# A change to a kernel

A Trainium2 kernel in Tile for eight cores. Each change is traced through the code before it is run; then its result is given, and at the end why.

## The inputs

From the reference program:

~~~python
kernel_name = 'mk_vit_tower_d1_tok_img2048_r4_c12fca'
~~~

The reference program's inputs, by name, type and shape, before any split over the cores:

~~~text
x: bfloat16 [8, 256, 64, 2]
L0_tok_log_dt: bfloat16 [256]
L0_tok_B_ri: bfloat16 [256, 64, 2]
L0_tok_inv_A_real: bfloat16 [256, 64]
L0_tok_A_imag: bfloat16 [256, 64]
L0_attn_w_in: bfloat16 [2048, 512]
L0_attn_w_param: bfloat16 [2064, 512]
L0_attn_w_out: bfloat16 [512, 1024]
L0_ffn_Wr: bfloat16 [32, 512]
L0_ffn_br: bfloat16 [32]
L0_ffn_W1: bfloat16 [32, 256, 512]
L0_ffn_W2: bfloat16 [32, 512, 256]
L0_ffn_Ws1: bfloat16 [512, 512]
L0_ffn_Ws2: bfloat16 [512, 512]
~~~

## The kernel

This version passes the check below.

~~~python
import concourse.bass as bass
import concourse.tile as tile
from concourse import mybir
from concourse.masks import make_identity
from concourse.kernels.custom_comms.mesh import tile_mesh_allgather_device, tile_mesh_alltoall_device
BF = mybir.dt.bfloat16
F32 = mybir.dt.float32
AF = mybir.ActivationFunctionType
ALU = mybir.AluOpType
GROUPS = [list(range(8))]
CORES = ("core_a", "core_b", "hbm")
CT_ = 128
def input_shard_spec():
    return {
        "x": (None, CORES, None, None),
        "L0_tok_log_dt": (CORES,),
        "L0_tok_B_ri": (CORES, None, None),
        "L0_tok_inv_A_real": (CORES, None),
        "L0_tok_A_imag": (CORES, None),
        "L0_ffn_W1": (CORES, None, None),
        "L0_ffn_W2": (CORES, None, None),
    }
def kernel(tc, ins, outs):
    nc = tc.nc
    out = outs[0]
    V, G, S, T = nc.vector, nc.gpsimd, nc.scalar, nc.tensor
    S.preload_act_table_set("natural_log_exp_and_others")
    from contextlib import ExitStack
    with ExitStack() as es:
        cst = es.enter_context(tc.sbuf_pool(name="cst", bufs=1))
        wts = es.enter_context(tc.sbuf_pool(name="wts", bufs=1))
        act = es.enter_context(tc.sbuf_pool(name="act", bufs=1))
        lp = es.enter_context(tc.sbuf_pool(name="lp", bufs=1))
        xgp = es.enter_context(tc.sbuf_pool(name="xgp", bufs=2))
        drp = es.enter_context(tc.tile_pool(name="drp", bufs=2, space=bass.MemoryType.DRAM))
        rlp = es.enter_context(tc.sbuf_pool(name="rlp", bufs=8))
        eatt = ExitStack()
        atw = eatt.enter_context(tc.sbuf_pool(name="atw", bufs=1))
        cx = act.tile([128, 2, 128], BF, name="cx")
        nar = act.tile([16, 2, 64], BF, name="nar")
        nai = act.tile([16, 2, 64], BF, name="nai")
        nb = act.tile([16, 2, 64, 2], BF, name="nb")
        ldt = act.tile([128, 16], BF, name="ldt")
        brb = cst.tile([128, 32], BF, name="brb")
        for a in range(2):
            nc.sync.dma_start(cx[:, a, :], ins["x"][:, a * 16:(a + 1) * 16].rearrange("c h n r -> c h (n r)"))
        nc.gpsimd.dma_start(nai[:], ins["L0_tok_A_imag"].rearrange("(a h) n -> h a n", a=2))
        nc.scalar.dma_start(nar[:], ins["L0_tok_inv_A_real"].rearrange("(a h) n -> h a n", a=2))
        nc.scalar.dma_start(nb[:], ins["L0_tok_B_ri"].rearrange("(a h) n r -> h a n r", a=2))
        for a in range(2):
            nc.gpsimd.dma_start(ldt[a * 64:(a + 1) * 64, :],
                                ins["L0_tok_log_dt"][a * 16:(a + 1) * 16].unsqueeze(0).to_broadcast([64, 16]))
        nc.scalar.dma_start(brb[:], ins["L0_ffn_br"][:].unsqueeze(0).to_broadcast([128, 32]))
        w_inT = atw.tile([128, 4, 2048], BF, name="w_inT")
        wbc = atw.tile([128, 4, 2, 1024], BF, name="wbc")
        wdt = atw.tile([128, 4, 16], BF, name="wdt")
        w_outT = atw.tile([128, 8, 512], BF, name="w_outT")
        wrT = wts.tile([128, 4, 32], BF, name="wrT")
        w1T = wts.tile([128, 4, 1024], BF, name="w1T")
        w2T = wts.tile([128, 2, 2048], BF, name="w2T")
        ws1T = wts.tile([128, 4, 512], BF, name="ws1T")
        ws2T = wts.tile([128, 4, 512], BF, name="ws2T")
        ident = cst.tile([128, 128], BF, name="ident")
        make_identity(nc, ident[:])
        identf = cst.tile([16, 16], F32, name="identf")
        V.tensor_copy(identf[:], ident[:16, :16])
        epsb = cst.tile([128, 1], F32, name="epsb")
        V.memset(epsb[:], 1.0e-5)
        onesd = cst.tile([128, 128], BF, name="onesd")
        V.memset(onesd[:], 1.0 / 512.0)
        selS = cst.tile([72, 8], BF, name="selS")
        V.memset(selS[:], 0.0)
        for k in range(3):
            V.tensor_copy(selS[32 * k:32 * k + 8, :], ident[32 * k:32 * k + 8, 32 * k:32 * k + 8])
        cmask = cst.tile([128, 2, 64], BF, name="cmask")
        V.memset(cmask[:], 0.0)
        for par in range(2):
            rows = slice(64 * par, 64 * par + 64)
            G.affine_select(out=cmask[rows], in_=cmask[rows], pattern=[[1, 2], [2, 64]], compare_op=ALU.is_ge,
                            fill=1.0e30, base=-par, channel_multiplier=-2)
        hT = act.tile([128, 8, 4, 32], BF, name="hT")
        PE, PL = mybir.EngineType.PE, mybir.EngineType.Pool
        with tc.sbuf_pool(name="tk", bufs=1) as tk, tc.psum_pool(name="tkp", bufs=1) as tkp, \
                tc.manual_schedule(engines={PL}):
            w_parT = tk.tile([128, 4, 2064], BF, name="w_parT")
            nc.sync.dma_start_transpose(w_parT[:], ins["L0_attn_w_param"][:, :])
            nc.sync.dma_start_transpose(w_inT[:], ins["L0_attn_w_in"][:, :])
            pT = tkp.tile([128, 320], BF, name="pT")
            for i, src in enumerate((nar[:].rearrange("h a n -> h (a n)"), nai[:].rearrange("h a n -> h (a n)"),
                                     nb[:, :, :, 0].rearrange("h a n -> h (a n)"),
                                     nb[:, :, :, 1].rearrange("h a n -> h (a n)"))):
                T.transpose(pT[:, i * 16:(i + 1) * 16], src, ident[:16, :16])
            cxv = cx[:].rearrange("p a (n r) -> p (a n) r", r=2)
            for r in range(2):
                T.transpose(pT[:, 64 + 128 * r:192 + 128 * r], cxv[:, :, r], ident[:])
            prm = tk.tile([128, 4, 16], F32, name="prm")
            V.tensor_copy(prm[:].rearrange("p a h -> p (a h)"), pT[:, 0:64])
            dt = tk.tile([128, 16], F32, name="dt")
            ex = tk.tile([128, 16], F32, name="ex")
            S.activation(dt[:], ldt[:], AF.Exp)
            S.activation(ex[:], prm[:, 0, :], AF.Exp)
            cc = tk.tile([128, 2, 8, 16], BF, name="cc")
            cn = tk.tile([128, 2, 8, 16], BF, name="cn")
            S.copy(cc[:, 0].rearrange("p c h -> p (c h)"), pT[:, 64:192])
            S.mul(cc[:, 1].rearrange("p c h -> p (c h)"), pT[:, 192:320], -1.0)
            S.mul(cn[:, 0].rearrange("p c h -> p (c h)"), pT[:, 192:320], -1.0)
            S.mul(cn[:, 1].rearrange("p c h -> p (c h)"), pT[:, 64:192], -1.0)
            def t16(n):
                return tk.tile([128, 16], F32, name=n)
            u, v, u2, v2, p_, pp, den, rr, q_ = (t16(n) for n in ("u", "v", "u2", "v2", "p_", "pp", "den", "rr", "q_"))
            stt = V.scalar_tensor_tensor
            stt(u[:], ex[:], -0.5, dt[:], op0=ALU.mult, op1=ALU.mult)
            stt(v[:], prm[:, 1, :], 0.5, dt[:], op0=ALU.mult, op1=ALU.mult)
            V.tensor_mul(v2[:], v[:], v[:])
            V.tensor_scalar(p_[:], u[:], -1.0, 1.0, op0=ALU.mult, op1=ALU.add)
            V.tensor_mul(pp[:], p_[:], p_[:])
            V.tensor_add(den[:], pp[:], v2[:])
            V.reciprocal(rr[:], den[:])
            V.tensor_mul(u2[:], u[:], u[:])
            V.tensor_add(q_[:], u2[:], v2[:])
            V.tensor_scalar(q_[:], q_[:], -1.0, 1.0, op0=ALU.mult, op1=ALU.add)
            DP = [tk.tile([128, 2, 16], F32, name="dp%d" % k) for k in range(9)]
            V.tensor_mul(DP[0][:, 0, :], q_[:], rr[:])
            stt(DP[0][:, 1, :], v[:], 2.0, rr[:], op0=ALU.mult, op1=ALU.mult)
            for k in range(1, 9):
                sq = tk.tile([128, 2, 16], F32, name="sq%d" % k)
                P = DP[k - 1]
                V.tensor_mul(sq[:], P[:], P[:])
                stt(DP[k][:, 1, :], P[:, 0, :], 2.0, P[:, 1, :], op0=ALU.mult, op1=ALU.mult)
                V.tensor_sub(DP[k][:, 0, :], sq[:, 0, :], sq[:, 1, :])
            sw, psw, vsw, ga, gb_ = (t16(n) for n in ("sw", "psw", "vsw", "ga", "gb_"))
            GP = tk.tile([128, 2, 4, 16], F32, name="GP")
            stt(sw[:], dt[:], 2.0, rr[:], op0=ALU.mult, op1=ALU.mult)
            G.tensor_mul(psw[:], p_[:], sw[:])
            G.tensor_mul(vsw[:], v[:], sw[:])
            G.tensor_mul(ga[:], prm[:, 2, :], psw[:])
            G.tensor_mul(gb_[:], prm[:, 3, :], vsw[:])
            G.tensor_sub(GP[:, 0, 0, :], ga[:], gb_[:])
            G.tensor_mul(ga[:], prm[:, 2, :], vsw[:])
            G.tensor_mul(gb_[:], prm[:, 3, :], psw[:])
            G.tensor_add(GP[:, 1, 0, :], ga[:], gb_[:])
            QF = tk.tile([128, 2, 16, 16], F32, name="QF")
            QB = tk.tile([128, 2, 128, 16], BF, name="QB")
            V.memset(QF[:, 0, 0, :], 1.0)
            V.memset(QF[:, 1, 0, :], 0.0)
            for k in range(7):
                m = 1 << k
                big = m >= 32
                Q, dty = (QB, BF) if big else (QF, F32)
                if big:
                    d = tk.tile([128, 2, 16], BF, name="db%d" % k)
                    V.tensor_copy(d[:], DP[k][:])
                else:
                    d = DP[k]
                if m == 16:
                    V.tensor_copy(QB[:, :, 0:16, :], QF[:])
                out_ = QF if m < 16 else QB
                t1 = tk.tile([128, 2, m, 16], dty, name="qa%d" % k)
                t2 = tk.tile([128, 2, m, 16], dty, name="qb%d" % k)
                dre = d[:, 0, :].unsqueeze(1).unsqueeze(1).to_broadcast([128, 2, m, 16])
                dim = d[:, 1, :].unsqueeze(1).to_broadcast([128, m, 16])
                V.tensor_mul(t1[:], Q[:, :, 0:m, :], dre)
                V.tensor_mul(t2[:, 0, :, :], Q[:, 1, 0:m, :], dim)
                V.tensor_mul(t2[:, 1, :, :], Q[:, 0, 0:m, :], dim)
                V.tensor_sub(out_[:, 0, m:2 * m, :], t1[:, 0], t2[:, 0])
                V.tensor_add(out_[:, 1, m:2 * m, :], t1[:, 1], t2[:, 1])
            for i in range(2):
                m = 1 << i
                d = DP[7 + i]
                g1 = tk.tile([128, 2, m, 16], F32, name="g1%d" % i)
                g2 = tk.tile([128, 2, m, 16], F32, name="g2%d" % i)
                G.tensor_mul(g1[:], GP[:, :, 0:m, :], d[:, 0, :].unsqueeze(1).unsqueeze(1).to_broadcast([128, 2, m, 16]))
                G.tensor_mul(g2[:, 0], GP[:, 1, 0:m, :], d[:, 1, :].unsqueeze(1).to_broadcast([128, m, 16]))
                G.tensor_mul(g2[:, 1], GP[:, 0, 0:m, :], d[:, 1, :].unsqueeze(1).to_broadcast([128, m, 16]))
                G.tensor_sub(GP[:, 0, m:2 * m, :], g1[:, 0], g2[:, 0])
                G.tensor_add(GP[:, 1, m:2 * m, :], g1[:, 1], g2[:, 1])
            GN = tk.tile([128, 2, 4, 16], BF, name="GN")
            G.tensor_copy(GN[:], GP[:])
            CP = tk.tile([128, 2, 4, 8, 16], BF, name="CP")
            c1 = tk.tile([128, 2, 4, 8, 16], BF, name="c1")
            c2 = tk.tile([128, 2, 4, 8, 16], BF, name="c2")
            for r in range(2):
                G.tensor_mul(c1[:, r], GN[:, 0].unsqueeze(2).to_broadcast([128, 4, 8, 16]),
                             cc[:, r].unsqueeze(1).to_broadcast([128, 4, 8, 16]))
                G.tensor_mul(c2[:, r], GN[:, 1].unsqueeze(2).to_broadcast([128, 4, 8, 16]),
                             cn[:, r].unsqueeze(1).to_broadcast([128, 4, 8, 16]))
            G.tensor_add(CP[:], c1[:], c2[:])
            for k in range(4):
                wv = w_parT[:, k, :].rearrange("p (h j) -> p h j", j=129)
                for b in range(2):
                    S.copy(wbc[:, k, b, :].rearrange("p (h d) -> p h d", d=64), wv[:, :, 1 + 64 * b:65 + 64 * b])
                S.copy(wdt[:, k, :], wv[:, :, 0])
            send1 = tk.tile([128, 8, 4, 32], BF, name="send1")
            pks = [tkp.tile([128, 16, 4, 8], F32, name="pk%d" % hh) for hh in range(2)]
            for h in range(16):
                for r in range(2):
                    for hh in range(2):
                        rows = slice(hh * 64, hh * 64 + 64)
                        T.matmul(pks[hh][:, h, :, :], QB[rows, r, :, h], CP[rows, r, :, :, h], start=(r == 0), stop=(r == 1))
            for hh in range(2):
                (V.tensor_copy if hh == 0 else S.copy)(
                    send1[:, :, :, hh * 16:(hh + 1) * 16].rearrange("p c a h -> p c a h"),
                    pks[hh][:].rearrange("p h a c -> p c a h"))
            tile_mesh_alltoall_device(tc, hT[:].rearrange("p r a h -> p r (a h)"),
                                      send1[:].rearrange("p c a h -> p c (a h)"), replica_groups=GROUPS)
        nc.sync.dma_start_transpose(w_outT[:], ins["L0_attn_w_out"][:, :])
        nc.sync.dma_start_transpose(wrT[:], ins["L0_ffn_Wr"][:, :])
        nc.sync.dma_start_transpose(ws1T[:], ins["L0_ffn_Ws1"][:, :])
        nc.sync.dma_start_transpose(w1T[:], ins["L0_ffn_W1"].rearrange("e m d -> (e m) d"))
        nc.sync.dma_start_transpose(w2T[:], ins["L0_ffn_W2"].rearrange("e d m -> (e d) m"))
        nc.sync.dma_start_transpose(ws2T[:], ins["L0_ffn_Ws2"][:, :])
        h2b = act.tile([128, 4, 256], BF, name="h2b")
        hs = act.tile([128, 4, 256], BF, name="hs")
        xs = act.tile([128, 2, 4 * CT_], BF, name="xs")
        zero = act.tile([8, 256], F32, name="zero")
        V.memset(zero[:], 0.0)
        ps_ = es.enter_context(tc.psum_pool(name="psm", bufs=1))
        psa = es.enter_context(tc.psum_pool(name="psa", bufs=2))
        at = eatt.enter_context(tc.sbuf_pool(name="at", bufs=2))
        atl = eatt.enter_context(tc.sbuf_pool(name="atl", bufs=4))
        def pt_a(shape, dt=F32, i=0):
            return ps_.tile(shape, dt, name="pa%d" % i, tag="pa%d" % i)
        def pt_b(shape, dt=F32):
            return psa.tile(shape, dt, name="pb", tag="pb")
        def pt_c(i, shape, dt=F32):
            return ps_.tile(shape, dt, name="pc%d" % i, tag="pc%d" % i)
        st_ = [dict() for _ in range(2)]
        def ln1(ch):
            d_ = st_[ch]
            hv = d_["hv"] = hT[:, 4 * ch:4 * ch + 4, :, :].rearrange("p r a h -> p a r h")
            st = pt_c(ch, [128, 2, 128])
            cen = at.tile([128, 4, 128], F32, name="cen1")
            sq = at.tile([128, 4, 128], BF, name="sqr1")
            rstd = at.tile([128, 128], F32, name="rstd1")
            for a in range(4):
                T.matmul(st[:, 0, :], onesd[:], hv[:, a], start=(a == 0), stop=(a == 3))
            for a in range(4):
                V.tensor_tensor(cen[:, a, :].rearrange("p (r h) -> p r h", r=4), hv[:, a],
                                st[:, 0, :].rearrange("p (r h) -> p r h", r=4), op=ALU.subtract)
            S.activation(sq[:], cen[:], AF.Square)
            yield
            for a in range(4):
                T.matmul(st[:, 1, :], onesd[:], sq[:, a, :], start=(a == 0), stop=(a == 3))
            S.activation(rstd[:], st[:, 1, :], AF.Ln, bias=epsb[:])
            S.activation(rstd[:], rstd[:], AF.Exp, scale=-0.5)
            xn1 = d_["xn1"] = at.tile([128, 4, 128], BF, name="xn1")
            V.tensor_mul(xn1[:], cen[:], rstd[:].unsqueeze(1).to_broadcast([128, 4, 128]))
            yield
            pd = pt_c(2 + ch, [128, 16])
            for k in range(4):
                T.matmul(pd[:], xn1[:, k, :], wdt[:, k, :], start=(k == 0), stop=(k == 3))
            ab = at.tile([128, 16], F32, name="ab")
            sp = at.tile([128, 16], F32, name="sp")
            spz = d_["spz"] = at.tile([8, 256], F32, name="spz")
            S.activation(ab[:], pd[:], AF.Abs)
            S.activation(ab[:], ab[:], AF.Exp, scale=-1.0)
            S.activation(ab[:], ab[:], AF.Ln, bias=1.0)
            V.scalar_tensor_tensor(sp[:], pd[:], 0.0, ab[:], op0=ALU.max, op1=ALU.add)
            nc.gpsimd.dma_start(spz[:].rearrange("z (t h) -> z t h", h=16), sp[:])
        def proj(ch):
            d_ = st_[ch]
            xn1 = d_["xn1"]
            XT = d_["XT"] = at.tile([128, 128, 8], BF, name="XT")
            BT = d_["BT"] = at.tile([128, 128, 8], BF, name="BT")
            CT = d_["CT"] = at.tile([128, 128, 8], BF, name="CT")
            CS = d_["CS"] = at.tile([128, 128, 8], BF, name="CS")
            SR = d_["SR"] = at.tile([128, 128, 8], BF, name="SR")
            Xp = d_["Xp"] = at.tile([128, 16, 64], BF, name="Xp")
            dst_ = {"x": XT, "r": SR, "b": BT, "c": CT}
            turn = -1
            for nm, g in (("r", 0), ("b", 0), ("r", 1), ("b", 1), ("c", 0), ("c", 1), ("x", 0), ("x", 1)):
                dst = dst_[nm]
                if True:
                    turn += 1
                    if ch == 0 and turn % 4 >= 2:
                        pp = pt_b([128, 4, 128])
                    else:
                        pp = pt_a([128, 4, 128], i=turn % 2)
                    for q in range(4):
                        o = (4 * g + q) * 128
                        for k in range(4):
                            if nm == "x":
                                w = w_inT[:, k, o:o + 128]
                            elif nm == "r":
                                w = w_inT[:, k, 1024 + o:1152 + o]
                            else:
                                w = wbc[:, k, 0 if nm == "b" else 1, o:o + 128]
                            T.matmul(pp[:, q, :], w, xn1[:, k, :], start=(k == 0), stop=(k == 3))
                    dv = dst[:, :, 4 * g:4 * g + 4].rearrange("p t h -> p h t")
                    if nm == "r":
                        e1 = at.tile([128, 4, 128], F32, name="e1")
                        S.activation(e1[:], pp[:], AF.Exp, scale=-1.0)
                        S.activation(e1[:], e1[:], AF.Ln, bias=1.0)
                        S.activation(e1[:], e1[:], AF.Exp, scale=-1.0)
                        V.tensor_tensor(dv, pp[:], e1[:], op=ALU.mult)
                    elif g == 0:
                        V.tensor_copy(dv, pp[:])
                    else:
                        S.copy(dv, pp[:])
                if (nm, g) == ("c", 1):
                    G.tensor_copy(CS[0:64], CT[64:128])
                    G.tensor_copy(CS[64:128], CT[0:64])
                yield
            XTf = XT[:].rearrange("p t h -> p (t h)")
            pxt = pt_c(3, [128, 16, 64], BF) if ch == 0 else pt_a([128, 16, 64], BF)
            for zt in range(16):
                for par in range(2):
                    rows = slice(64 * par, 64 * par + 64)
                    T.transpose(pxt[rows, zt, :], XTf[rows, zt * 64:(zt + 1) * 64], ident[rows, rows])
            V.tensor_copy(Xp[:], pxt[:])
        def decay(ch):
            d_ = st_[ch]
            spz = d_["spz"]
            Ss = at.tile([8, 256], F32, name="Ss")
            S3 = d_["S3"] = at.tile([72, 256], BF, name="S3")
            r1 = at.tile([8, 256], F32, name="r1")
            r2 = at.tile([8, 256], F32, name="r2")
            r1b = at.tile([8, 256], BF, name="r1b")
            Scol = d_["Scol"] = at.tile([128, 2, 8], F32, name="Scol")
            G.memset(S3[:], 0.0)
            V.tensor_tensor_scan(Ss[:], spz[:], zero[:], 0.0, op0=ALU.add, op1=ALU.add)
            V.tensor_copy(S3[0:8, :], Ss[:])
            V.tensor_sub(r1[:], Ss[:], S3[0:8, :])
            V.tensor_copy(S3[32:40, :], r1[:])
            V.tensor_copy(r1b[:], r1[:])
            V.tensor_sub(r2[:], r1[:], r1b[:])
            V.tensor_copy(S3[64:72, :], r2[:])
            psc = pt_c(2 + ch, [128, 2, 8])
            Sv = Ss[:].rearrange("z (j q par) -> z j q par", j=2, par=2)
            for j in range(2):
                for par in range(2):
                    T.matmul(psc[64 * par:64 * par + 64, j, :], Sv[:, j, :, par], identf[:8, :8], start=True, stop=True)
            V.tensor_copy(Scol[:], psc[:])
            CM = d_["CM"] = at.tile([128, 8, 2, 128], F32, name="CM")
            cm = cmask[:].rearrange("p a q -> p (a q)").unsqueeze(1).to_broadcast([128, 8, 128])
            for b in range(2):
                G.tensor_tensor(CM[:, :, b], cm, Scol[:, b].unsqueeze(2).to_broadcast([128, 8, 128]), op=ALU.subtract)
        def ssd(ch):
            d_ = st_[ch]
            BT, CT, CS, SR, Xp, S3, Scol, CM = (d_[k] for k in ("BT", "CT", "CS", "SR", "Xp", "S3", "Scol", "CM"))
            S3v = S3[:].rearrange("z (j q par) -> z j par q", j=2, par=2)
            Bf, Cf, Csf = (t_[:].rearrange("p t h -> p (t h)") for t_ in (BT, CT, CS))
            yT = d_["yT"] = d_["XT"]
            yf = yT[:].rearrange("p t h -> p (t h)")
            srf = SR[:].rearrange("p t h -> p (t h)")
            py = {}
            Ls, scs = {}, {}
            def spread(zp):
                pl = pt_b([128, 2, 2, 128])
                L = Ls[zp] = atl.tile([128, 2, 3, 128], BF, name="L")
                D = atl.tile([128, 2, 2, 128], F32, name="D")
                for i in range(2):
                    z = 2 * zp + i
                    T.matmul(pl[:, i], selS[:, z:z + 1].to_broadcast([72, 128]), S3v, start=True, stop=True)
                V.tensor_tensor(D[:], pl[:], CM[:, 2 * zp:2 * zp + 2], op=ALU.add)
                for i in range(2):
                    z = 2 * zp + i
                    S.activation(L[:, i, 2], pl[:, i, 1], AF.Exp, scale=-1.0, bias=Scol[:, 0, z:z + 1])
                S.activation(L[:, :, 0:2], D[:], AF.Exp, scale=-1.0)
            def scores(zp):
                for i, z in enumerate((2 * zp, 2 * zp + 1)):
                    sp_ = pt_c(i, [128, 3, 2, 64])
                    q = z * 128
                    for c0, c1, blks in ((0, 64, slice(0, 3, 2)), (64, 128, 1)):
                        for pi in range(2):
                            for pj in range(2):
                                rows = slice(64 * pj, 64 * pj + 64)
                                C_ = Cf if pi == pj else Csf
                                T.matmul(sp_[rows, blks, pi, :], Bf[rows, q + c0:q + c1], C_[rows, q + c0:q + 128],
                                         start=True, stop=True)
                    sc = scs[z] = atl.tile([128, 3, 2, 64], BF, name="sc")
                    V.tensor_mul(sc[:], sp_[:], Ls[zp][:, i].rearrange("p b (r q) -> p b r q", r=2))
            def apply(zp):
                zq = zp // 2
                if zp % 2 == 0:
                    py[zq] = pt_c(2 + zq, [128, 4, 128])
                for z in (2 * zp, 2 * zp + 1):
                    sc = scs.pop(z)
                    for par in range(2):
                        o = py[zq][64 * par:64 * par + 64, z % 4, :]
                        T.matmul(o[:, 0:64], Xp[:, 2 * z, :], sc[:, 0, par, :], start=True, stop=True)
                        T.matmul(o[:, 64:128], Xp[:, 2 * z, :], sc[:, 2, par, :], start=True, stop=False)
                        T.matmul(o[:, 64:128], Xp[:, 2 * z + 1, :], sc[:, 1, par, :], start=False, stop=True)
                if zp % 2 == 1:
                    V.tensor_mul(yf[:, zq * 512:(zq + 1) * 512], py[zq][:].rearrange("p z i -> p (z i)"),
                                 srf[:, zq * 512:(zq + 1) * 512])
            spread(0)
            yield
            for zp in range(4):
                scores(zp)
                yield
                if zp < 3:
                    spread(zp + 1)
                    yield
                apply(zp)
                yield
        def outproj(ch):
            d_ = st_[ch]
            yT = d_["yT"]
            tok = slice(ch * CT_, (ch + 1) * CT_)
            po = pt_c(2, [128, 4, 128]) if ch == 0 else pt_a([128, 4, 128])
            for d in range(4):
                for f in range(8):
                    T.matmul(po[:, d, :], w_outT[:, f, d * 128:(d + 1) * 128], yT[:, :, f], start=(f == 0), stop=(f == 7))
            h2T = lp.tile([128, 4, 128], F32, name="h2T")
            for d in range(4):
                V.tensor_tensor(h2T[:, d, :].rearrange("p (r h) -> p r h", r=4), po[:, d, :].rearrange("p (r h) -> p r h", r=4),
                                d_["hv"][:, d], op=ALU.add)
            S.copy(h2b[:, :, tok], h2T[:])
            yield
            st = pt_c(3, [128, 2, 128]) if ch == 0 else pt_a([128, 2, 128])
            cen2 = at.tile([128, 4, 128], F32, name="cen1")
            sq2 = at.tile([128, 4, 128], BF, name="sqr1")
            rstd2 = at.tile([128, 128], F32, name="rstd1")
            for a in range(4):
                T.matmul(st[:, 0, :], onesd[:], h2b[:, a, tok], start=(a == 0), stop=(a == 3))
            V.tensor_tensor(cen2[:], h2T[:], st[:, 0, :].unsqueeze(1).to_broadcast([128, 4, 128]), op=ALU.subtract)
            S.activation(sq2[:], cen2[:], AF.Square)
            yield
            for a in range(4):
                T.matmul(st[:, 1, :], onesd[:], sq2[:, a, :], start=(a == 0), stop=(a == 3))
            S.activation(rstd2[:], st[:, 1, :], AF.Ln, bias=epsb[:])
            S.activation(rstd2[:], rstd2[:], AF.Exp, scale=-0.5)
            V.tensor_tensor(xs[:, ch, :].rearrange("p (a t) -> p a t", a=4), cen2[:],
                            rstd2[:].unsqueeze(1).to_broadcast([128, 4, 128]), op=ALU.mult)
            xgs.append(gather_tokens(ch))
        xgs, gbs = [], []
        def gather_tokens(ch):
            xg = xgp.tile([128, 8, 4 * CT_], BF, name="xg")
            tile_mesh_allgather_device(tc, xg[:], xs[:, ch, :], "R p f -> S p R f", replica_groups=GROUPS)
            return xg
        def router(ch):
            pr_ = pt_a([128, 32], i=1)
            for k in range(4):
                T.matmul(pr_[:], xs[:, ch, k * CT_:(k + 1) * CT_], wrT[:, k, :], start=(k == 0), stop=(k == 3))
            lg = lp.tile([128, 32], F32, name="lg")
            sg = lp.tile([128, 32], F32, name="sg")
            V.tensor_tensor(lg[:], pr_[:], brb[:], op=ALU.add)
            S.activation(lg[:], lg[:], AF.Exp, scale=-1.0)
            V.tensor_scalar_add(lg[:], lg[:], 1.0)
            V.reciprocal(sg[:], lg[:])
            sgp = sg[:].rearrange("p (g a b) -> p g a b", a=2, b=2)
            hi = lp.tile([128, 8, 2], F32, name="hi")
            lo = lp.tile([128, 8, 2], F32, name="lo")
            gw = lp.tile([128, 12], F32, name="gw")
            mk = lp.tile([128, 34], F32, name="mk")
            m1, m2, m3, v8, gm, w8 = (lp.tile([128, 8], F32, name=n) for n in ("m1", "m2", "m3", "v8", "gm", "w8"))
            gr = lp.tile([128, 12], F32, name="gr")
            er = lp.tile([128, 34], F32, name="er")
            wt = lp.tile([128, 32], F32, name="wt")
            ws = lp.tile([128, 1], F32, name="ws")
            gt_ = lp.tile([128, 32], BF, name="gt_")
            G.memset(gw[:], -7.0)
            G.memset(mk[:], -7.0)
            V.tensor_tensor(hi[:], sgp[:, :, :, 0], sgp[:, :, :, 1], op=ALU.max)
            V.tensor_tensor(lo[:], sgp[:, :, :, 0], sgp[:, :, :, 1], op=ALU.min)
            V.tensor_tensor(m1[:], hi[:, :, 0], hi[:, :, 1], op=ALU.max)
            V.tensor_tensor(m2[:], hi[:, :, 0], hi[:, :, 1], op=ALU.min)
            V.tensor_tensor(m3[:], lo[:, :, 0], lo[:, :, 1], op=ALU.max)
            V.tensor_tensor(m2[:], m2[:], m3[:], op=ALU.max)
            V.tensor_tensor(gw[:, 0:8], m1[:], m2[:], op=ALU.add)
            V.max(v8[:], gw[:])
            V.memset(v8[:, 4:8], -7.0)
            V.match_replace(gr[:], v8[:], gw[:], -3.0)
            V.tensor_single_scalar(gm[:], gr[:, 0:8], -2.0, op=ALU.is_lt)
            V.tensor_tensor(mk[:, 0:32].rearrange("p (g e) -> p g e", e=4), sg[:].rearrange("p (g e) -> p g e", e=4),
                            gm[:].unsqueeze(2).to_broadcast([128, 8, 4]), op=ALU.mult)
            V.max(w8[:], mk[:])
            V.memset(w8[:, 6:8], -7.0)
            V.match_replace(er[:], w8[:], mk[:], -3.0)
            V.scalar_tensor_tensor(wt[:], er[:, 0:32], -2.0, sg[:], op0=ALU.is_lt, op1=ALU.mult)
            V.reduce_sum(ws[:], wt[:], axis=mybir.AxisListType.X)
            V.tensor_scalar_add(ws[:], ws[:], 1.0e-20)
            V.reciprocal(ws[:], ws[:])
            V.tensor_scalar(gt_[:], wt[:], ws[:], 2.5, op0=ALU.mult, op1=ALU.mult)
            yield
            gs = lp.tile([4, 8, CT_], BF, name="gs")
            pg = pt_a([4, 8, CT_], BF, i=1)
            for r in range(8):
                T.transpose(pg[:, r, :], gt_[:, 4 * r:4 * r + 4], ident[:])
            V.tensor_copy(gs[:], pg[:])
            gd = drp.tile([4, 8, CT_], BF, name="gd")
            tile_mesh_alltoall_device(tc, gd[:], gs[:], replica_groups=GROUPS)
            gb = [xgp.tile([128, 8, CT_], BF, name="gb%d" % e) for e in range(4)]
            for e in range(4):
                nc.sync.dma_start(gb[e][:].rearrange("p r t -> p (r t)"),
                                  gd[e].rearrange("r t -> (r t)").unsqueeze(0).to_broadcast([128, 8 * CT_]))
            gbs.append(gb)
        base = [lp.tile([CT_, 512], F32, name="base%d" % ch) for ch in range(2)]
        def shared_expert(ch):
            tok = slice(ch * CT_, (ch + 1) * CT_)
            for m in range(4):
                ps = pt_a([128, CT_], i=m % 2)
                for k in range(4):
                    T.matmul(ps[:], ws1T[:, k, m * 128:(m + 1) * 128], xs[:, ch, k * CT_:(k + 1) * CT_],
                             start=(k == 0), stop=(k == 3))
                rl = lp.tile([128, CT_], BF, name="rls%d" % m)
                S.activation(rl[:], ps[:], AF.Relu)
                V.tensor_mul(hs[:, m, tok], rl[:], rl[:])
            yield
            pf = pt_c(2, [CT_, 512]) if ch == 0 else pt_a([CT_, 512])
            for d in range(4):
                pfd = pf[:, d * 128:(d + 1) * 128]
                for m in range(4):
                    T.matmul(pfd, hs[:, m, tok], ws2T[:, m, d * 128:(d + 1) * 128], start=(m == 0), stop=False)
                T.matmul(pfd, h2b[:, d, tok], ident[:], start=False, stop=True)
            S.copy(base[ch][:], pf[:])
        def run(*gens):
            for g in gens:
                next(g, None)
        rls, hxs = {}, {}
        def unit(n):
            return n // 16, (n // 8) % 2, (n // 2) % 4, n % 2
        def up(n, bank=None):
            ch, q, e, m = unit(n)
            ps = pt_b([128, 4, CT_]) if bank is None else pt_c(bank, [128, 4, CT_])
            for k in range(4):
                T.matmul(ps[:], w1T[:, k, e * 256 + m * 128:e * 256 + (m + 1) * 128],
                         xgs[ch][:, 4 * q:4 * q + 4, k * CT_:(k + 1) * CT_], start=(k == 0), stop=(k == 3))
            rls[n] = rlp.tile([128, 4, CT_], BF, name="rl")
            S.activation(rls[n][:], ps[:], AF.Relu)
        l0, l1, p0, p1, z0, z1, o0, o1, r0, r1, s0, s1 = (
            f(ch) for f in (ln1, proj, ssd, outproj, router, shared_expert) for ch in range(2))
        eo = es.enter_context(ExitStack())
        eo.enter_context(tc.manual_schedule(engines={PE, PL}))
        run(l0, l1, l0, l1, l0, p0, l1, p0, p0, p0, p0)
        decay(0)
        run(p0, p0, p0, z0, p1, p0)
        decay(1)
        run(z0, p1, z0, z0, z0, p1, z0, z0, z0, p1, z0, z0, z0, p1, z0)
        run(p1, o0, p1, p1, o0, z1, p1, z1, o0, z1, z1, z1, z1, r0, z1, z1, s0, z1, z1, z1)
        up(0)
        run(z1)
        up(1)
        run(o1)
        up(2)
        run(r0)
        up(3)
        run(o1)
        up(4)
        up(5)
        run(o1)
        eatt.close()
        hxp = es.enter_context(tc.sbuf_pool(name="hx", bufs=18))
        mo = es.enter_context(tc.sbuf_pool(name="mo", bufs=3))
        sn = es.enter_context(tc.sbuf_pool(name="sn", bufs=1))
        def gate(n):
            ch, q, e, m = unit(n)
            rl = rls.pop(n)
            rg = mo.tile([128, 4, CT_], BF, name="rg")
            V.tensor_mul(rg[:], rl[:], gbs[ch][e][:, 4 * q:4 * q + 4, :])
            hxs[n] = hxp.tile([128, 4, CT_], BF, name="hx")
            V.tensor_mul(hxs[n][:], rg[:], rl[:])
        sd0 = sn.tile([CT_, 8, 512], BF, name="sd0")
        pos = {}
        def down(n):
            ch, q, e, m = unit(n)
            if n % 8 == 0:
                pos[q] = [pt_c(r, [CT_, 512]) for r in range(4)]
            for r in range(4):
                T.matmul(pos[q][r][:], hxs[n][:, r, :], w2T[:, m, e * 512:(e + 1) * 512],
                         start=(n % 8 == 0), stop=(n % 8 == 7))
            if n % 8 == 7:
                for r in range(4):
                    (V.tensor_copy if r % 2 == 0 else S.copy)(sd0[:, 4 * q + r, :], pos[q][r][:])
        def exchange(sd, w, i):
            rv = sn.tile([CT_, 8, w], BF, name="rv%d" % i)
            tile_mesh_alltoall_device(tc, rv[:], sd[:], replica_groups=GROUPS, stream="rv%d" % i)
            return rv
        def combine(ch, rv, c0, w, i, on_pe=False):
            cols = slice(c0, c0 + w)
            fo = sn.tile([CT_, w], BF, name="fo%d" % i)
            if on_pe:
                pf = pt_a([CT_, w])
                for r in range(8):
                    T.matmul(pf[:], ident[:], rv[:, r, :], start=(r == 0), stop=(r == 7))
                V.tensor_tensor(fo[:], pf[:], base[ch][:, cols], op=ALU.add)
            else:
                s4 = sn.tile([CT_, 4, w], BF, name="s4_%d" % i)
                s2 = sn.tile([CT_, 2, w], BF, name="s2_%d" % i)
                s1 = sn.tile([CT_, w], F32, name="s1_%d" % i)
                V.tensor_tensor(s4[:], rv[:, 0:4, :], rv[:, 4:8, :], op=ALU.add)
                V.tensor_tensor(s2[:], s4[:, 0:2, :], s4[:, 2:4, :], op=ALU.add)
                V.tensor_tensor(s1[:], s2[:, 0, :], s2[:, 1, :], op=ALU.add)
                V.tensor_tensor(fo[:], s1[:], base[ch][:, cols], op=ALU.add)
            fg = sn.tile([CT_, 8, w], BF, name="fg%d" % i)
            tile_mesh_allgather_device(tc, fg[:], fo[:], "R p f -> S p R f", replica_groups=GROUPS, stream="fg%d" % i)
            nc.sync.dma_start(out[:, ch * CT_:(ch + 1) * CT_, cols].rearrange("c t d -> t c d"), fg[:])
        run(s0)
        up(6)
        gate(0)
        gate(1)
        run(r1)
        up(7)
        gate(2)
        gate(3)
        down(0)
        down(1)
        up(8)
        up(9)
        for n in (4, 5, 6):
            gate(n)
            down(n - 2)
            up(n + 6)
        for n in range(7, 26):
            gate(n)
            up(n + 6)
            if n - 2 < 16:
                down(n - 2)
            if n in (9, 13):
                run(s1)
            if n == 11:
                run(r1)
            if n == 17:
                rv0 = exchange(sd0, 512, 0)
        for n in range(26, 32):
            gate(n)
            if n == 26:
                combine(0, rv0, 0, 512, 0)
        eo.close()
        eo.enter_context(tc.manual_schedule(engines={PE, PL}))
        last = None
        for i, (c0, w) in enumerate(((0, 256), (256, 128), (384, 128))):
            sd = sn.tile([CT_, 8, w], BF, name="sdh%d" % i)
            for r in range(8):
                po = pt_c(r % 4, [CT_, w])
                for n in range(8):
                    e, m = n // 2, n % 2
                    T.matmul(po[:], hxs[16 + 8 * (r // 4) + n][:, r % 4, :], w2T[:, m, e * 512 + c0:e * 512 + c0 + w],
                             start=(n == 0), stop=(n == 7))
                S.copy(sd[:, r, :], po[:])
            rv = exchange(sd, w, 1 + i)
            if last:
                combine(*last)
            last = (1, rv, c0, w, 1 + i)
        combine(*last, on_pe=True)
~~~

## The check

Each version is built for the chip and then run in the instruction-level simulator with its race detector on. The run must end, and the outputs must be finite and agree with the reference within bounds. A version can fail by a data race, a semaphore race, a deadlock, NaN or inf, wrong values, a read of memory that it has not written, or a refusal by the build. The simulator fills memory that was never written with NaN and refuses most reads of bytes that still belong to an earlier tile. Tile gives a tile its slot at its first write; tiles of one tag take their slots in the order in which the code first writes them, while other ready work may be reordered; a deadlock over slots is found when the kernel is built.

## Change 1, to the kernel above

~~~diff
--- before.py
+++ after.py
@@ -72,12 +72,6 @@
         V.memset(selS[:], 0.0)
         for k in range(3):
             V.tensor_copy(selS[32 * k:32 * k + 8, :], ident[32 * k:32 * k + 8, 32 * k:32 * k + 8])
-        cmask = cst.tile([128, 2, 64], BF, name="cmask")
-        V.memset(cmask[:], 0.0)
-        for par in range(2):
-            rows = slice(64 * par, 64 * par + 64)
-            G.affine_select(out=cmask[rows], in_=cmask[rows], pattern=[[1, 2], [2, 64]], compare_op=ALU.is_ge,
-                            fill=1.0e30, base=-par, channel_multiplier=-2)
         hT = act.tile([128, 8, 4, 32], BF, name="hT")
         PE, PL = mybir.EngineType.PE, mybir.EngineType.Pool
         with tc.sbuf_pool(name="tk", bufs=1) as tk, tc.psum_pool(name="tkp", bufs=1) as tkp, \
@@ -298,8 +292,8 @@
                     else:
                         S.copy(dv, pp[:])
                 if (nm, g) == ("c", 1):
-                    G.tensor_copy(CS[0:64], CT[64:128])
-                    G.tensor_copy(CS[64:128], CT[0:64])
+                    V.tensor_copy(CS[0:64], CT[64:128])
+                    V.tensor_copy(CS[64:128], CT[0:64])
                 yield
             XTf = XT[:].rearrange("p t h -> p (t h)")
             pxt = pt_c(3, [128, 16, 64], BF) if ch == 0 else pt_a([128, 16, 64], BF)
@@ -331,13 +325,9 @@
                 for par in range(2):
                     T.matmul(psc[64 * par:64 * par + 64, j, :], Sv[:, j, :, par], identf[:8, :8], start=True, stop=True)
             V.tensor_copy(Scol[:], psc[:])
-            CM = d_["CM"] = at.tile([128, 8, 2, 128], F32, name="CM")
-            cm = cmask[:].rearrange("p a q -> p (a q)").unsqueeze(1).to_broadcast([128, 8, 128])
-            for b in range(2):
-                G.tensor_tensor(CM[:, :, b], cm, Scol[:, b].unsqueeze(2).to_broadcast([128, 8, 128]), op=ALU.subtract)
         def ssd(ch):
             d_ = st_[ch]
-            BT, CT, CS, SR, Xp, S3, Scol, CM = (d_[k] for k in ("BT", "CT", "CS", "SR", "Xp", "S3", "Scol", "CM"))
+            BT, CT, CS, SR, Xp, S3, Scol = (d_[k] for k in ("BT", "CT", "CS", "SR", "Xp", "S3", "Scol"))
             S3v = S3[:].rearrange("z (j q par) -> z j par q", j=2, par=2)
             Bf, Cf, Csf = (t_[:].rearrange("p t h -> p (t h)") for t_ in (BT, CT, CS))
             yT = d_["yT"] = d_["XT"]
@@ -348,15 +338,17 @@
             def spread(zp):
                 pl = pt_b([128, 2, 2, 128])
                 L = Ls[zp] = atl.tile([128, 2, 3, 128], BF, name="L")
-                D = atl.tile([128, 2, 2, 128], F32, name="D")
                 for i in range(2):
                     z = 2 * zp + i
                     T.matmul(pl[:, i], selS[:, z:z + 1].to_broadcast([72, 128]), S3v, start=True, stop=True)
-                V.tensor_tensor(D[:], pl[:], CM[:, 2 * zp:2 * zp + 2], op=ALU.add)
                 for i in range(2):
                     z = 2 * zp + i
-                    S.activation(L[:, i, 2], pl[:, i, 1], AF.Exp, scale=-1.0, bias=Scol[:, 0, z:z + 1])
-                S.activation(L[:, :, 0:2], D[:], AF.Exp, scale=-1.0)
+                    S.activation(L[:, i, 0:3:2], pl[:, i], AF.Exp, scale=-1.0, bias=Scol[:, 0, z:z + 1])
+                    S.activation(L[:, i, 1], pl[:, i, 1], AF.Exp, scale=-1.0, bias=Scol[:, 1, z:z + 1])
+                for par in range(2):
+                    d = L[64 * par:64 * par + 64, :, 0:2, :]
+                    G.affine_select(out=d, in_=d, pattern=[[0, 2], [0, 2], [1, 2], [2, 64]], compare_op=ALU.is_ge,
+                                    fill=0.0, base=-par, channel_multiplier=-2)
             def scores(zp):
                 for i, z in enumerate((2 * zp, 2 * zp + 1)):
                     sp_ = pt_c(i, [128, 3, 2, 64])
~~~

### Trace

1. The hunks, in order.
 - Hunk 1 drops `cmask` (const pool, Vector memset, two Pool selects).
 - Hunk 2 moves the half swap `CS` <- `CT` from Pool to Vector.
 - Hunk 3 drops `CM` (F32, 8 KiB per partition per slot, two slots) and two Pool subtracts in `decay`.
 - Hunk 3 also takes `CM` out of the tuple in `ssd`.
 - Hunk 4 drops `D` and the Vector add. It writes L blocks 0 and 2 with one Exp and block 1 with another, both from `pl`, then zeroes the future entries of blocks 0 and 1 with two Pool selects on SBUF.

2. Removed names. `cmask` was read only by `cm` in `decay`, `CM` only in `spread`, and `D` only in `spread`. All three readers are gone, and the tuple in `ssd` now has seven names for seven keys. SBUF use only falls. Closed.

3. The CS swap on Vector. `V.tensor_copy(CS[0:64], CT[64:128])` has one SBUF input starting at partition 64 and an output starting at 0. The quadrant hang needs two SBUF tensor inputs starting in different quadrants, and a copy has one. `V.tensor_copy(S3[32:40, :], r1[:])` already moves data between partition starts in the same way. CT is complete: `("c", 0)` and `("c", 1)` write columns 0:4 and 4:8 of the last dimension before the branch. The two copies fill all 128 partitions of CS before `scores` reads `Csf`. Closed.

4. Do the block indices agree with the old arithmetic? Old: L0 = exp(-(pl0 + mask - Scol0)), L1 = exp(-(pl1 + mask - Scol1)), L2 = exp(-pl1 + Scol0). New: `L[:, i, 0:3:2]` picks blocks 0 and 2, shape [128, 2, 128], from `pl[:, i]`, also [128, 2, 128], with bias `Scol[:, 0, z:z+1]`. This gives L0 = exp(-pl0 + Scol0) and L2 = exp(-pl1 + Scol0). `L[:, i, 1]` takes `pl[:, i, 1]` with `Scol[:, 1, z:z+1]`. For zp=0, z is 0 and 1; for zp=2, 4 and 5; for zp=3, 6 and 7, inside the 8 columns of Scol. All three blocks agree.

5. Does the mask pick the same entries? Pool handles rows 64*par to 64*par+63. Its index is a + 2q - 2p - par, with a the column parity and q in 0..63. Column position is 2q+a, since S3v is laid out `j par q`. Row position is 2p+par, since `Sv[:, j, :, par]` goes to partitions 64*par onward. For par=0, p=0 everything is kept. For par=1, p=31 the row position is 63, so a=0, q=31 (62) is filled and a=1, q=31 (63) is kept. For par=1, p=63 only a=1, q=63 (127) survives. The removed mask used the same base, multiplier and last two pattern pairs; false gave 1e30 and so exp 0, and now gives 0. The leading zero steps repeat this over i and both blocks.

6. Is the select legal? `d` is [64, 2, 2, 128], 512 elements per partition, and the pattern counts 2*2*2*64 = 512. L is bf16 in SBUF, so Pool touches no PSUM. Four pattern pairs equal the four `step_elem`/`num_elem` pairs of an operand. The factoring differs from the AP's (128 against 2 by 64), though element order is the same. The Trainium skill does not say whether a builder compares the factorings, so a small doubt stays. In place, each core reads and writes its own partitions at equal positions, and the two halves are disjoint.

7. Order over L. For each zp, four activations write L, two selects rewrite blocks 0 and 1, and `scores` reads all of L on Vector. All accesses go through the tile L, so Tile supplies the dependencies. No second Vector reader of `pl` remains; PE writes and ScalarE reads, ordered by the same tracking.

8. Can the Pool order lock up? Pool and PE follow the written order. The selects of `spread(zp)` need the Exps, which need the matmuls of that `spread`, all written earlier. The first select follows `decay(0)`, so Scol and S3 precede it. Slots: tag `L` has four, and a chain holds at most two at once (`spread(zp+1)` comes before `apply(zp)` but after `scores(zp)`). The fifth L waits for a reader written earlier. Pool's collectives for `o0` precede later selects but wait on none of them. Closed.

9. Numerical range: what does Exp see before the mask? In the masked area the exponent is S_j - S_i with j > i, hence positive. The extreme is 127 softplus terms. At a pre-activation of zero each is 0.693, total 88.0, just below the fp32 and bf16 exponent limit near 88.72. With pre-activation variance 0.2 the mean is near 0.718 and the total near 91, so +inf can be written to L at far corners. The old code never formed it, since adding 1e30 made the exponent hugely negative.

10. Does that inf reach anything? The corners with j far above i lie in blocks 0 and 1 and fail `is_ge`, so the select replaces them with 0.0; the replacement is a selection, not a product by zero. Block 2 has i in the second half and j in the first, so its exponent is at most zero. `scores` therefore reads finite L: kept entries have i >= j and lie at or below one apart from rounding. The `scores` columns are masked before any multiplication, so inf times zero cannot arise. The stated check requires finite outputs; a monitor that objects to an intermediate inf would stop here, which leaves a real risk of E.

11. Precision. Old D held pl plus minus Scol in fp32 before Exp; the new path does scale and bias in one fp32 fused step. Both round to bf16 L. No loss.

12. Weighing. Indexing, mask, slots and order all close. The riskiest new access is the Exp over unmasked future entries, closed for downstream readers by `fill=0.0` in the select. What remains is an objection to a transient inf, then the pattern factoring. The forecast is a pass, with E as the main alternative.

Verdict before the run: it passes the check (chance of passing: 66 in 100).

### Result

The version produced NaN or inf.

~~~text
concourse.bass_interp.WorkerFailure: Worker process crashed during simulation: 1 (exit code 1), 2 (exit code 1), 3 (exit code 1), 4 (exit code 1), 5 (exit code 1), 6 (exit code 1), 7 (exit code 1), 8 (exit code 1)
Worker 1 raised bass_rust.NonfiniteError: dt.float32@pb_713_set:[[512, 128], [1, 256]]_acted has 2 nonfinite elements, 0.006103515625%
(The other workers' errors are in this exception's `raised`, and on stderr.)
~~~

## Trying a fix

Step 9 found it: `pb` is `pl`, the 256 columns are `pl[:, i]`, and 2 of 128*256 is the printed share. The Exp must itself stay finite, so shift both `Scol` blocks down by 64 ln 2 and restore 2^64 after the PSUM sums.

~~~diff
--- before.py
+++ after.py
@@ -325,5 +325,5 @@
                 for par in range(2):
                     T.matmul(psc[64 * par:64 * par + 64, j, :], Sv[:, j, :, par], identf[:8, :8], start=True, stop=True)
-            V.tensor_copy(Scol[:], psc[:])
+            V.tensor_scalar_add(Scol[:], psc[:], -44.3614195558365)
         def ssd(ch):
             d_ = st_[ch]
@@ -375,6 +375,7 @@
                         T.matmul(o[:, 64:128], Xp[:, 2 * z + 1, :], sc[:, 1, par, :], start=False, stop=True)
                 if zp % 2 == 1:
-                    V.tensor_mul(yf[:, zq * 512:(zq + 1) * 512], py[zq][:].rearrange("p z i -> p (z i)"),
-                                 srf[:, zq * 512:(zq + 1) * 512])
+                    V.scalar_tensor_tensor(yf[:, zq * 512:(zq + 1) * 512], py[zq][:].rearrange("p z i -> p (z i)"),
+                                           18446744073709551616.0, srf[:, zq * 512:(zq + 1) * 512],
+                                           op0=ALU.mult, op1=ALU.mult)
             spread(0)
             yield
~~~

The Exp now stays finite up to an unshifted exponent near 133, against an estimate near 91. All three L blocks carry the same factor 2^-64, undone before `yf` is rounded. Kept terms vanish only below about e^-43, and bf16 rounding is relative, so values should hold. No tile or instruction is added. The risks are a larger decay sum than estimated, or a fault in the selects that this stop hid; both look small. Chance of passing: 84 in 100.

The patched version passed the check.

The run confirms that the shift keeps each activation result finite on the check's inputs and that the 2^64 factor keeps the outputs within bounds; it was not run on a chip. The patch cures the fault up to an exponent near 133 and adds no order. It gives up range: kept factors under about e^-43 leave fp32's normal range. Clamping the exponent before the Exp would remove the limit.

## Why change 1 failed

The rule that decides the case comes from the message: `NonfiniteError` is raised on the activated value itself, so a select that overwrites the entry later does not help. Before the change, `cmask` with `fill=1.0e30` went through `CM` into `D` ahead of the Exp, which made every future exponent hugely negative.

On a chip only the checker objects, since `fill=0.0` replaces the inf entries before `scores` reads L.

The trace in hindsight. Step 9 found the overflow, and step 10 was right that the select keeps the inf from `scores`; it also named a monitor of intermediate values as a risk. Its slip was to lean on "The stated check requires finite outputs": the check as printed also lists "NaN or inf" among the faults by which a version fails, without limiting it to outputs.

Step 12 put the transient inf first among the remaining risks, which was right, but its forecast of a pass was false.

The doubt in step 6 over the pattern factoring did not matter: the patched version keeps the same `affine_select` lines and passed.

To carry over. When a change moves a causal mask from before an Exp to after it, bound the exponent over the masked entries too, because this simulator reports a nonfinite activation result even if a later select overwrites it.
